# A change to a kernel

A Trainium2 kernel in raw Bass. Each change is traced through the code before it is run; then its result is given, and at the end why.

## The inputs

The reference program's inputs, by name, type and shape:

~~~text
L0_attn_X: float32 [2, 1024, 128]
L0_attn_Wq: float32 [8, 8]
L0_attn_Wk: float32 [8, 8]
L0_attn_Wv: float32 [8, 8]
L0_attn_Wo: float32 [128, 128]
L0_attn_bo: float32 [128]
L0_ffn_w_gate: float32 [128, 8]
L0_ffn_b_gate: float32 [8]
L0_ffn_W1: float32 [8, 128, 512]
L0_ffn_b1: float32 [8, 512]
L0_ffn_W2: float32 [8, 512, 128]
L0_ffn_b2: float32 [8, 128]
L1_attn_W_attn: float32 [128, 384]
L1_attn_b_attn: float32 [384]
L1_attn_W_proj: float32 [128, 128]
L1_attn_b_proj: float32 [128]
L1_attn_bias_table: float32 [32, 16]
L1_ffn_W_gate: float32 [128, 8]
L1_ffn_b_gate: float32 [8]
L1_ffn_W1: float32 [8, 128, 128]
L1_ffn_b1: float32 [8, 128]
L1_ffn_W2: float32 [8, 128, 128]
L1_ffn_b2: float32 [8, 128]
L2_attn_Wq: float32 [128, 128]
L2_attn_bq: float32 [128]
L2_attn_Wk: float32 [128, 128]
L2_attn_bk: float32 [128]
L2_attn_Wv: float32 [128, 128]
L2_attn_bv: float32 [128]
L2_attn_Wo: float32 [128, 128]
L2_attn_bo: float32 [128]
L2_ffn_w_gate: float32 [352, 128]
L2_ffn_w_up: float32 [352, 128]
L2_ffn_w_down: float32 [128, 352]
L3_attn_ln_w: float32 [128]
L3_attn_ln_b: float32 [128]
L3_attn_Wh: float32 [128, 512]
L3_attn_bh: float32 [512]
L3_attn_Wqk: float32 [128, 128]
L3_attn_bqk: float32 [128]
L3_attn_qk_w: float32 [4, 128]
L3_attn_qk_b: float32 [4, 128]
L3_attn_rel_table: float32 [32]
L3_attn_Wout: float32 [256, 128]
L3_attn_bout: float32 [128]
L3_ffn_attn_mask: bool [512, 512]
L3_ffn_Wg: float32 [128, 16]
L3_ffn_Wq: float32 [16, 128, 64]
L3_ffn_bq: float32 [16, 64]
L3_ffn_Wkv: float32 [16, 128, 128]
L3_ffn_bkv: float32 [16, 128]
L3_ffn_Wo: float32 [16, 64, 128]
L3_ffn_bo: float32 [128]
L3_ffn_ln_g: float32 [128]
L3_ffn_ln_b: float32 [128]
~~~

## The kernel

This version passes the check below. Parts that the changes do not touch are left out, as marked.

~~~python
from contextlib import ExitStack
import numpy as np
import concourse.bass as bass
from concourse import mybir
F32 = mybir.dt.float32
BF16 = mybir.dt.bfloat16
I32 = mybir.dt.int32
ALU = mybir.AluOpType
ACT = mybir.ActivationFunctionType
AX = mybir.AxisListType
P = 128
BATCH = 2
# ... lines 13 to 16 left out
HEADS = 16
# ... lines 18 to 26 left out
QUAD = 4
NQUAD = BATCH * HEADS // QUAD
# ... lines 29 to 33 left out
HALF = P // 2
REACH = 112
NEARBY = HALF + REACH
# ... lines 37 to 45 left out
EARLY = [34, 39, 44, 49, 64]
class Order:
# ... lines 48 to 52 left out
    def settle(self):
        if self.base is None:
# ... lines 55 to 69 left out
def front_phase(nc, S, name, layer, xn, loads=None):
    with nc.cleanup_on_exit(), ExitStack() as ctx:
# ... lines 72 to 75 left out
        first = loads is not None
# ... lines 77 to 104 left out
        def _(pe):
# ... lines 106 to 109 left out
            for c in range(CHUNKS + 1):
# ... lines 111 to 118 left out
                if k < 0:
                    continue
# ... lines 121 to 149 left out
        def _(act):
# ... lines 151 to 160 left out
            def middle(j):
# ... lines 162 to 166 left out
            for c in range(CHUNKS + 1):
# ... lines 168 to 171 left out
                if k < 0:
                    continue
                for side in range(2):
# ... lines 175 to 181 left out
                    if j >= 1:
                        middle(j - 1)
            middle(2 * CHUNKS - 1)
# ... lines 185 to 190 left out
        def _(dve):
            own = Order(nc, ctx, dve, f"{name}_dve")
            nc.vector.memset(eps[:], LN_EPS).then_inc(eps_set, 1)
            if first:
                for i in range(2):
                    own.done(nc.vector.memset(S.wfp[352 - 2 * P:P, (3 * i + 2) * P:(3 * i + 3) * P], 0.0))
                for q in range(6, NQUAD + 1):
# ... lines 198 to 322 left out
def router(S):
    at = 6 * P
    place = {}
    for n, cols in (("pick", NT * EXPERTS), ("rank", NT * EXPERTS), ("count", EXPERTS), ("blocks", EXPERTS), ("end", EXPERTS),
# ... lines 327 to 342 left out
def load_first_pass(eng, S, causal, q, pr, jj):
# ... lines 344 to 347 left out
    if causal:
        dmas.append(eng.dma_start(S.bias_a[64 * jj:64 * (jj + 1), buf, pr, :], S.hankel(q * QUAD + (2 * pr + jj), PARTS)))
    return dmas
def unit_columns(unit, causal):
    return (512 * unit[2], min(512 * (unit[2] + 1), (unit[1] + 1) * P)) if causal else (0, SEQ)
def first_pass_starts(uses, groups, lows, causal):
    n = len(uses)
    cost = [0.3 if type(u) is str else 0.2 + np.ptp(unit_columns(u, causal)) / 1000 for u in uses]
    total = sum(cost)
    before = np.cumsum([0] + cost * 3) / total
    width = np.array([512 - lo for lo in lows])
    begun = np.concatenate([[0], np.cumsum(width) / width.sum()])
    second = [h for h, kt in groups].index(1)
    rows = LATENCY[causal]
    ahead = max(before[uses.index("turn") + 1] + rows, before[n + uses.index("late") + 1] + rows - begun[second])
# ... lines 363 to 383 left out
def attention_phase(nc, S, name, causal, loads=(), weights=None, sort=False):
    HTILES = BT // 2
    units = [(pr, qt, k, jj) for h in range(2) for pr in range(2) for qt in range(HTILES * h, HTILES * (h + 1))
             for k in range(1 + h if causal else 1) for jj in range(2)]
    uses = units[:2] + ["late"] + units[2:18] + ["turn"] + units[18:]
    USES = len(uses)
    LATE, TURN = uses.index("late"), uses.index("turn")
    NM, WIDE = (4, 512) if causal else (2, SEQ)
    groups = [(h, kt) for h in range(2) for kt in range(4 * h + 4 if causal else BT)]
    lows = [max(kt * P - 512 * h, 0) if causal else 0 for h, kt in groups]
    starts = first_pass_starts(uses, groups, lows, causal)
    G = len(groups)
    opening = EARLY + starts[len(EARLY):] if causal else starts
# ... lines 397 to 399 left out
    layer = 1 if causal else 0
    tiles_from = NQUAD * USES + 1
    tile_every = (starts[0] - (tiles_from - NQUAD * USES)) // BT
    A_DMA, B_DMA = (96, 176) if causal else (64, 112)
    AROWS, BROWS = (ROWS + BT, SROWS + BT) if causal else (ROWS, SROWS)
    COLS = HALF if causal else P
    assert G % 2 == 0 and starts[0] < USES + LATE
    with nc.cleanup_on_exit(), ExitStack() as ctx:
# ... lines 408 to 410 left out
        if causal:
# ... lines 412 to 416 left out
        if weights is not None:
# ... lines 418 to 438 left out
        if sort:
            E = EXPERTS
            R = router(S)
# ... lines 442 to 464 left out
        def _(sp):
            def load_a(q, pr):
                for jj in range(2):
                    for dma in load_first_pass(sp, S, causal, q, pr, jj):
                        dma.then_inc(a_loaded[pr], 16)
            def load_b(q, buf):
# ... lines 471 to 478 left out
                if causal:
# ... lines 480 to 499 left out
            ahead = causal
# ... lines 501 to 508 left out
            for q in range(NQUAD):
                if q:
                    sp.wait_ge(m_empty, NM + q * USES + (LATE + 1))
# ... lines 512 to 522 left out
                sp.wait_ge(m_empty, NM + q * USES + (TURN + 1))
# ... lines 524 to 527 left out
                if q + 1 == NQUAD:
# ... lines 529 to 536 left out
            sp.wait_ge(m_empty, NM + NQUAD * USES + 1)
            load_rows(NQUAD - 1, 1)
            if sort:
# ... lines 540 to 547 left out
        def _(pool):
# ... lines 549 to 556 left out
            def add_bias():
                if sort:
# ... lines 559 to 562 left out
            def reach(q, use):
                pool.wait_ge(m_full, q * USES + use)
# ... lines 565 to 574 left out
            def slots():
                order = Order(nc, ctx, pool, f"{name}_slots")
                over_t = lambda a: a.unsqueeze(1).to_broadcast([P, NT, E])
                count, blocks, end, first, rank = (R[n] for n in ("count", "blocks", "end", "first", "rank"))
                order.step(nc.gpsimd.tensor_scalar(count, count, MAGIC, None, ALU.add))
                order.step(nc.gpsimd.tensor_scalar(blocks, count, MAGIC, None, ALU.subtract))
                order.step(nc.gpsimd.tensor_copy(end, blocks))
                for e in range(1, E):
                    order.step(nc.gpsimd.tensor_tensor(end[:, e:e + 1], end[:, e - 1:e], blocks[:, e:e + 1], ALU.add))
                nc.gpsimd.tensor_tensor(first, end, blocks, ALU.subtract).then_inc(ends_ready, 1)
# ... lines 585 to 592 left out
            def load_sorted(first, end):
                pool.dma_start(S.sorted[:, first:end, :], S.sorted_dram.rearrange("(b p) c -> p b c", p=P)[:, first:end, :]
# ... lines 595 to 614 left out
            if not sort:
                add_bias()
                for q in range(NQUAD - 1):
# ... lines 618 to 665 left out
            pool.wait_ge(sums_loaded, 16 * (NQUAD - 1))
            pool.wait_ge(rows_moved, 16 * QUAD * (NQUAD - 3))
        @block.tensor
        def _(pe):
            def transpose_maxima(n, units_done, quads_done, h):
                pe.wait_ge(m_empty, max(NM + units_done, n + 1))
                if quads_done and causal:
# ... lines 673 to 675 left out
            def a_use(q, use):
                bank = (q * USES + use) % NM
                if q == 0 and use == LATE:
                    return
                if uses[use] in ("late", "turn"):
                    late = uses[use] == "late"
                    transpose_maxima(q * USES + use, q * USES + (use - 2), q if late else 0, 1 if late else 0)
                    yield
                    return
                pr, qt, k, jj = uses[use]
                if (qt, jj) == (0, 0):
                    if q:
                        pe.wait_ge(a_loaded[pr], A_DMA * q)
                    else:
                        pe.wait_ge(S.first_loaded[pr], A_DMA)
                pe.wait_ge(m_empty, q * USES + (use + 1))
                left, right = unit_columns(uses[use], causal)
                rows, mine = slice(64 * jj, 64 * jj + AROWS), slice(64 * jj, 64 * (jj + 1))
                turn = S.anti[mine, 64 * (1 - jj):64 * (2 - jj)]
                for lo in range(left, right, 512):
                    hi = min(lo + 512, right)
                    at = [qt * P + COLS * c for c in range(P // COLS)]
                    near = [(max(n - REACH, lo), min(n + HALF, hi)) if causal else (0, 0) for n in at]
                    for c, (first, end) in enumerate(near):
                        last = nc.tensor.matmul(mbank[COLS * c:COLS * (c + 1), bank, lo - left:hi - left],
                                                S.a_still[rows, q % 2, pr, at[c]:at[c] + COLS],
                                                S.a_moving[rows, q % 2, pr, lo:hi],
                                                start=True, stop=first >= end)
                    yield
                    for c, (first, end) in enumerate(near):
                        if first < end:
                            shift = REACH - at[c]
                            last = nc.tensor.matmul(mbank[COLS * c:COLS * (c + 1), bank, first - left:end - left], turn,
                                                    bias_a[mine, q % 2, pr, first + shift:end + shift], start=False, stop=True)
                    yield
                last.then_inc(m_full, 2 if (q, use) == (0, LATE - 1) else 1)
            def scores(q, g, j, buf):
                h, kt = groups[g]
                s = g * QUAD + j
                pr, jj = j // 2, j % 2
                if kt == 0:
                    pe.wait_ge(rows_loaded[h], q * 64 + 64)
                step = q * STEPS + s
                pe.wait_ge(p_full, step + (NE if s == 0 and (STEPS - 1) % NE == 0 else 1))
                lo = lows[g]
                rows, mine = slice(64 * jj, 64 * jj + BROWS), slice(64 * jj, 64 * (jj + 1))
                turn = S.anti[mine, 64 * (1 - jj):64 * (2 - jj)]
                near = causal and kt >= 4 * h - 1
                for c in range(P // COLS):
                    at = kt * P + COLS * c
                    last = nc.tensor.matmul(ebank[COLS * c:COLS * (c + 1), s % NE, lo:512],
                                            S.b_still[rows, buf, pr, at:at + COLS], S.b_moving[rows, buf, h, pr, lo:512],
                                            start=True, stop=not near)
                yield
                for part in range(PARTS if near else 0):
                    for c in range(2):
                        at = kt * P + HALF * c - 512 * h
                        first, end = max(at, 0), min(at + NEARBY, 512)
                        if first < end:
                            last = nc.tensor.matmul(ebank[HALF * c:HALF * (c + 1), s % NE, first:end], turn,
                                                    bias_b[mine, buf, pr, part, first - at:end - at],
                                                    start=False, stop=part == PARTS - 1)
                    yield
                last.then_inc(e_full, 1)
            def values(q, g, buf):
                h, kt = groups[g]
                if kt == 0:
                    pe.wait_ge(acc_empty, q * 2 + (h + 1))
                pe.wait_ge(p_full, q * STEPS + (g * QUAD + QUAD + NE))
                lo = lows[g]
                for j in range(QUAD):
                    last = nc.tensor.matmul(acc[32 * j:32 * (j + 1), lo:512], slot_v[:, buf, j, kt, :],
                                            probs[:, g % 2, j, lo:512], start=kt == 0,
                                            stop=g + 1 == G or groups[g + 1][0] != h)
                last.then_inc(p_empty, 1)
            def issue(*steps):
                steps = list(steps)
                while steps:
                    steps = [s for s in steps if next(s, True) is None]
            def turn(q):
                buf = q % 2
                pe.wait_ge(b_loaded[buf], q // 2 * B_DMA + B_DMA)
                for g in range(G):
                    at = starts if q else opening
                    n, end = q * USES + at[g], q * USES + at[g + 1]
                    middle = (n + end) // 2
                    if causal:
                        issue(scores(q, g, 0, buf), scores(q, g, 1, buf))
                        issue(first_pass(n, middle))
                        issue(scores(q, g, 2, buf))
                        previous(q, g)
                        issue(scores(q, g, 3, buf))
                        issue(first_pass(middle, end))
                    else:
                        issue(scores(q, g, 0, buf))
                        issue(scores(q, g, 1, buf))
                        issue(first_pass(n, middle))
                        issue(scores(q, g, 2, buf))
                        previous(q, g)
                        issue(scores(q, g, 3, buf))
                        issue(first_pass(middle, end))
            def previous(q, g):
                if g:
# ... lines 779 to 787 stand in the diff
                    elif n >= tiles_from and (n - tiles_from) % tile_every == 0 and (n - tiles_from) // tile_every < BT:
                        projected((n - tiles_from) // tile_every)
                        yield
            def projected(t):
                n = tiles_from + t
                pe.wait_ge(m_empty, NQUAD * USES + max(t + 2, NM + 1))
                pe.wait_ge(divided, 1)
                project_tile(nc, S, layer, t, mbank[:, n % NM, 0:P]).then_inc(m_full, 1)
            def bias_rows(side):
                if side == 0:
                    pe.wait_ge(table_loaded, 32)
                    pe.wait_ge(rel_filled, 1)
                to = ebank[0:HEADS, NE - 1, 0:W] if side else acc[0:HEADS, 0:W]
                nc.tensor.matmul(to, rel, table[:, side * W:(side + 1) * W], start=True, stop=True).then_inc(rows_full, 1)
            pe.sem_inc(p_empty, 2)
            pe.wait_ge(zeroed, 1)
            if sort:
                for side in range(2):
                    issue(first_pass(10 * side, 10 * side + 10))
                    bias_rows(side)
            issue(first_pass(20 if sort else 0, opening[0]))
            for q in range(NQUAD):
                turn(q)
            values(NQUAD - 1, G - 1, (NQUAD - 1) % 2)
        @block.scalar
        def _(act):
            nc.scalar.preload_act_table(ACT.Exp)
            for k in range(CHUNKS // BATCH):
                for side in range(2):
                    for dma in store_split(act, S, k, side, OTHERS):
                        dma.then_inc(S.stored[k], 16)
            if sort:
                act.wait_ge(rows_full, 1)
                nc.scalar.copy(brow, acc[0:HEADS, 0:W]).then_inc(acc_empty, 1)
                act.sem_inc(p_full, NE - 1)
                act.wait_ge(rows_full, 2)
                nc.scalar.copy(bparts[:, 3, :], ebank[0:HEADS, NE - 1, 0:W]).then_inc(p_full, 1)
            else:
                act.sem_inc(p_full, NE)
                act.sem_inc(acc_empty, 1)
            act.wait_ge(m_empty, NM + (TURN + 1))
            for dma in load_maxima(act, 0, 0, 1):
                dma.then_inc(rows_loaded[0], 16)
            def copy_out(n):
                q, h = divmod(n, 2)
                end = max(g for g in range(G) if groups[g][0] == h)
                act.wait_ge(p_empty, q * G + (end + 3))
                nc.scalar.copy(S.vo[:, q, 512 * h:512 * (h + 1)], acc[:]).then_inc(acc_empty, 1)
            for q in range(NQUAD):
                for g, (h, kt) in enumerate(groups):
                    act.wait_ge(p_empty, q * G + (g + 1))
                    for j in range(QUAD):
                        s = g * QUAD + j
                        act.wait_ge(e_full, q * STEPS + (s + 1))
                        if kt == 0 and j == 3 and q + h:
                            copy_out(2 * q + h - 1)
                        nc.scalar.activation(probs[:, g % 2, j, lows[g]:512], ebank[:, s % NE, lows[g]:512],
                                             ACT.Exp).then_inc(p_full, 1)
            copy_out(2 * NQUAD - 1)
        @block.vector
        def _(dve):
            dve.sem_inc(m_empty, NM)
            nc.vector.memset(negmax[:], 0.0).then_inc(zeroed, 1)
            if sort:
                nc.vector.memset(rel[BUCKETS:BUCKETS + 1, :], 1.0).then_inc(rel_filled, 1)
            dve.wait_ge(zeroed, 1)
            def split(index, number, loads, bank, h):
                dve.wait_ge(m_full, index)
                if loads is not None:
                    dve.wait_ge(rows_loaded[h], loads)
                src = mbank[0:2 * BT, bank, 0:P]
                nc.vector.tensor_copy(mparts[:, h, 0, :], src).then_inc(part_ready, 1)
                dve.wait_ge(part_ready, number)
                nc.vector.tensor_tensor(mparts[:, h, 1, :], src, mparts[:, h, 0, :],
                                        ALU.subtract).then_inc(m_empty, 1)
            def invert():
                dve.wait_ge(sums_loaded, 16 * BQ)
                nc.vector.reciprocal(inverse[:], S.sums[:]).then_inc(inverted, 1)
            def quad(q, loaded, earlier):
                for use, what in enumerate(uses):
                    if use == TURN + 3 and q == BQ + 2:
                        invert()
                    index = q * USES + (use + 1)
                    if what == "late":
                        if q:
                            split(index, q * 2, q * 64 - 64 if earlier else None, (index - 1) % NM, 1)
                    elif what == "turn":
                        split(index, q * 2 + 1, q * 64 if loaded else None, (index - 1) % NM, 0)
                    else:
                        pr, qt, k, jj = what
                        dve.wait_ge(m_full, index)
                        at = jj * BT + pr * HTILES + qt % HTILES
                        to = negmax2 if k else negmax[:, qt // HTILES, :]
                        left, right = unit_columns(what, causal)
                        nc.vector.tensor_reduce(to[:, at:at + 1], mbank[:, (index - 1) % NM, 0:right - left],
                                                AX.X, ALU.max, negate=True
                                                ).then_inc(m_empty, 2 if (q, use) == (0, LATE - 1) else 1)
                if causal:
                    dve.wait_ge(m_empty, NM + (q + 1) * USES)
                    nc.vector.tensor_tensor(negmax[:, 1, :], negmax[:, 1, :], negmax2[:], ALU.min
                                            ).then_inc(combined, 1)
            for q in range(NQUAD):
                quad(q, q >= 1, q >= 2)
            split(NQUAD * USES + 1, NQUAD * 2, NQUAD * 64 - 64, NQUAD * USES % NM, 1)
            if sort:
# ... lines 893 to 895 left out
                order.step(nc.vector.tensor_tensor(R["past"], numbers.unsqueeze(2).to_broadcast([P, NB, E]),
                                                   R["end"].unsqueeze(1).to_broadcast([P, NB, E]), ALU.is_ge))
# ... lines 898 to 921 left out
            if weights is not None:
# ... lines 923 to 938 left out
            def add_tiles(first, end):
                for t in range(first, end):
# ... lines 941 to 946 left out
            if weights is not None:
# ... lines 948 to 954 left out
            dve.wait_ge(m_empty, NM + NQUAD * USES + 1 + BT)
# ... lines 956 to 958 left out
def experts_and_projection(nc, S, name):
    BETWEEN = [9, 12, 15, 18]
    YB = 6
    with nc.cleanup_on_exit(), ExitStack() as ctx:
# ... lines 963 to 973 left out
        bank = lambda n, k: ctx.enter_context(nc.psum_tensor(f"{name}_{n}", [P, k, 512], F32))
        tp, hp, yp = bank("tp", 1), bank("hp", 2), bank("yp", 1)
        pr = bank("pr", 2)
        (turned, x_ready, h_full, h_done, y_full, raw_ready, y_ready, tokens_ready, summed, w_ready,
         sums_loaded, rows_moved, inverted, inverse_stored, inverses_loaded, divided, product, added) = (
            sem(n) for n in ("turned", "x_ready", "h_full", "h_done", "y_full", "raw_ready", "y_ready",
                             "tokens_ready", "summed", "w_ready", "sums_loaded", "rows_moved", "inverted", "inverse_stored",
                             "inverses_loaded", "divided", "product", "added"))
# ... lines 982 to 988 left out
        def _(pe):
# ... lines 990 to 1012 left out
            def project(i):
# ... lines 1014 to 1017 left out
                project_tile(nc, S, 0, BT + i, pr[:, i % 2, 0:P]).then_inc(product, 1)
# ... lines 1019 to 1047 left out
        def _(dve):
# ... lines 1049 to 1060 left out
            def project(i):
                dve.wait_ge(product, i + 1)
# ... lines 1063 to 1109 left out
        def _(sp):
            gather_sums(sp, S, NQUAD - 1).then_inc(sums_loaded, 16)
            for dma in gather_rows(sp, S, NQUAD - 1):
# ... lines 1113 to 1127 left out
def moe_phase(nc, S, name, w1, b1, w2, b2):
# ... lines 1129 to 1135 left out
    with nc.cleanup_on_exit(), ExitStack() as ctx:
# ... lines 1137 to 1149 left out
        sums_loaded, rows_moved, inverted, inverse_stored, inverses_loaded, divided, product, projected = (
            sem(n) for n in ("sums_loaded", "rows_moved", "inverted", "inverse_stored", "inverses_loaded", "divided", "product",
# ... lines 1152 to 1171 left out
        def _(pe):
# ... lines 1173 to 1196 left out
            def project(k):
# ... lines 1198 to 1203 left out
                last.then_inc(product, 1)
# ... lines 1205 to 1215 left out
        def _(act):
            for i, (c, e) in enumerate(pairs):
# ... lines 1218 to 1222 left out
                if c == 0:
                    continue
# ... lines 1225 to 1257 left out
        def _(sp):
            gather_sums(sp, S, NQUAD - 1).then_inc(sums_loaded, 16)
            for dma in gather_rows(sp, S, NQUAD - 1):
# ... lines 1261 to 1272 left out
        def _(dve):
# ... lines 1274 to 1317 left out
            for i, (c, e) in enumerate(pairs):
# ... lines 1319 to 1329 left out
                if i in PROJECT:
                    k = PROJECT.index(i)
                    part = S.x[:, BT + CT * k:BT + CT * (k + 1), :]
                    dve.wait_ge(product, k + 1)
# ... lines 1334 to 1353 left out
def fp4_steps(nc, own, src, out, blocks, tmp):
# ... lines 1355 to 1360 left out
    own.step(V.tensor_reduce(big, wide(src), AX.X, ALU.max, apply_absolute_value=True))
# ... lines 1362 to 1368 left out
    if out is None:
# ... lines 1370 to 1373 left out
def second_phase(nc, S, name):
    F = 352
    FC = [(0, P), (P, P), (2 * P, F - 2 * P)]
    G = 2
    NG = NT // G
    W = CT * P
    HALF = NT * P // 2
    with nc.cleanup_on_exit(), ExitStack() as ctx:
# ... lines 1382 to 1417 left out
        bank = lambda n, b: ctx.enter_context(nc.psum_tensor(f"{name}_{n}", [P, b, 512], F32))
# ... lines 1419 to 1421 left out
        (eps_set, ones_set, var_ready, std_ready, xn_ready, tp_full, tp_empty, q_full, q_expo, q_relu, q_ready, k_full,
         z_ready, k_expo, k_relu, k_ready, v_full, v_ready, kv_full, kv_taken, state_ready, biased, xu_ready, xq_ready,
         o_full, den_ready, r_ready, y_ready, y_turned, y_copied, product, moved, lifted, x_left,
         gu, siluted, h_ready, rounded, hq_ready, h_turned, h_copied, down, added) = (
            sem(n) for n in (
# ... lines 1427 to 1429 left out
                "r_ready", "y_ready", "y_turned", "y_copied", "product", "moved", "lifted", "x_left", "gate_up", "silu", "h_ready",
# ... lines 1431 to 1438 left out
        def _(pe):
# ... lines 1440 to 1513 left out
            def project_y(g):
# ... lines 1515 to 1520 left out
                last.then_inc(product, 1)
# ... lines 1522 to 1585 left out
        def _(act):
# ... lines 1587 to 1614 left out
            def take_y(g):
                act.wait_ge(y_turned, g + 1)
                if g >= 2:
                    act.wait_ge(product, g - 1)
# ... lines 1619 to 1685 left out
        def _(dve):
# ... lines 1687 to 1759 left out
            def move(g):
                dve.wait_ge(product, g + 1)
# ... lines 1762 to 1815 left out
            def measure(first, end):
                dve.wait_ge(added, end)
                for t in range(first, end):
                    own.done(V.bn_stats(stats[:, t, :], S.x[:, t, :]))
                own.settle()
                for t in range(first, end):
# ... lines 1822 to 1862 left out
        bank = lambda n, k: ctx.enter_context(nc.psum_tensor(f"{name}_{n}", [P, k, 512], F32))
# ... lines 1864 to 2152 left out
def tile_masks():
    i = np.arange(SEQ)
    mine = i[None, :] // P == np.arange(BT)[:, None]
    second = i[None, :] % P >= HALF
    return np.stack([(mine & second).astype(np.float32), np.where(mine & ~second, NEG, 0.0).astype(np.float32)], axis=1)
# ... lines 2158 to 2170 left out
    earlier = i[:, None] // GROUP < i[None, :] // GROUP
# ... lines 2172 to 2242 left out
    S.first_stored = nc.alloc_semaphore(f"first_stored_{layer}")
    S.stored = [nc.alloc_semaphore(f"stored{k}_{layer}") for k in range(CHUNKS)]
    S.first_loaded = [nc.alloc_semaphore(f"first_loaded{pr}_{layer}") for pr in range(2)]
def network(nc, I, out, layers=(0, 1, 2, 3)):
    with ExitStack() as ctx:
        sb = lambda n, s, d=F32: ctx.enter_context(nc.sbuf_tensor(n, s, d))
        S = Store()
        S.x = sb("x", [P, NT, P])
        S.xn = sb("xn", [P, NT, P])
        S.xnT = sb("xnT", [P, TOK])
        S.ident = sb("ident", [P, P])
        S.anti32 = sb("anti32", [P, P])
        S.anti = sb("anti", [P, P], BF16)
        S.b_row = sb("b_row", [P, 6, P])
        S.b2col = sb("b2col", [P, 1])
        S.same_head = sb("same_head", [P, P])
        S.head_of = sb("head_of", [P, HEADS])
        S.wfp = sb("wfp", [P, 6 * P + 352])
        S.bqk_raw = sb("bqk_raw", [P, 2])
        S.bqk = sb("bqk", [P, 2])
        S.wt0 = sb("wt0", [P, 3, P])
        S.wot = sb("wot", [P, 4, P])
        S.gate_w = sb("gate_w", [P, 2, EXPERTS])
        S.gate_b = sb("gate_b", [P, 2, EXPERTS])
        S.falling = sb("falling", [P, EXPERTS])
        S.b1 = sb("b1", [P, EXPERTS])
        S.ranks = sb("ranks", [P, 3 * P + 2 * EXPERTS + NT + NB])
        S.slot = sb("slot", [P, NT], I32)
        S.expert_at = sb("expert_at", [P, NB], I32)
        S.b2_1 = sb("b2_1", [EXPERTS, P])
        S.w_dram = nc.dram_tensor("w_rows", (EXPERTS, TOK), F32).ap()
        S.quad_mask = sb("quad_mask", [P, 2, P])
        S.lin_mask = sb("lin_mask", [P, P])
        S.table3 = sb("table3", [BUCKETS, 2 * P])
        S.rel3 = sb("rel3", [BUCKETS, 1])
        S.wh3 = sb("wh3", [P, 4 * P])
        S.wqk3 = sb("wqk3", [P, P])
        S.wo3 = sb("wo3", [P, 2, P])
        S.bh3 = sb("bh3", [P, HIDDEN])
        S.col3 = sb("col3", [P, 3])
        S.ln3 = sb("ln3", [P, 2])
        S.row3 = sb("row3", [P, 3, P])
        S.aff3_raw = sb("aff3_raw", [P, 8])
        S.aff3 = sb("aff3", [P, 8])
        S.row3_dram = nc.dram_tensor("row3_dram", (1, 2 * P), F32).ap()
        S.bv = S.b_row[:, 2, :]
        stack = nc.dram_tensor("stack", (BATCH, P, NP_, 2, SEQ), BF16)
        S.trow = nc.dram_tensor("trow", (BATCH * HEADS, PARTS + 1, P + NEAR), BF16)
        S.stack = stack.ap()
        S.stack_heads = S.stack.rearrange("b (h d) n s t -> (b h) (d n) (s t)", h=HEADS)
        def hankel(n, part):
            at = S.trow.ap()[bass.ds(n, 1)].offset
            W = P + NEAR
            if part is None:
                return bass.AP(S.trow, at + P - HALF, [[1, HALF], [W, PARTS], [1, NEARBY]])
            return bass.AP(S.trow, at + part * W + NEAR - NEARBY, [[1, HALF], [1, NEARBY]])
        S.hankel = hankel
        first_half = ctx.enter_context(ExitStack())
        early = lambda n, s, d=F32: first_half.enter_context(nc.sbuf_tensor(n, s, d))
        S.vo = early("vo", [P, NQUAD + 1, SEQ])
        S.a_still = early("a_still", [P, 2, 2, SEQ], BF16)
        S.a_moving = early("a_moving", [P, 2, 2, SEQ], BF16)
        S.b_still = early("b_still", [P, 2, 2, SEQ], BF16)
        S.b_moving = early("b_moving", [P, 2, 2, 2, 512], BF16)
        S.wa1 = early("wa1", [P, 3 * P])
        S.inverse_dram = nc.dram_tensor("inverses", (HEADS * SEQ,), F32).ap()
        S.sums = early("sums", [P, P])
        S.heads_out = early("heads_out", [P, 2, P])
        S.sorted_dram = nc.dram_tensor("sorted_rows", (NB * P, ROW), F32).ap()
        S.spread_dram = nc.dram_tensor("spread_rows", (TOK + NB * P, P), F32).ap()
        S.expert_rows = I["expert_rows"]
        S.empty_rows = I["empty_rows"][:, 0:ROW]
        layer0 = ctx.enter_context(ExitStack())
        mine = lambda n, s, d=F32: layer0.enter_context(nc.sbuf_tensor(n, s, d))
        S.xr = mine("xr", [P, NT, ROW])
        S.expert = mine("expert", [P, EXPERTS, ERW])
        S.sorted = mine("sorted", [P, NB, ROW])
        S.wqk = [[S.wt0[:, 0, :], S.wt0[:, 1, :]], [S.wa1[:, 0:P], S.wa1[:, P:2 * P]]]
        S.wv = [S.wt0[:, 2, :], S.wa1[:, 2 * P:3 * P]]
        S.buckets, S.bias_table, S.tile_masks = I["buckets"], I["L1_attn_bias_table"], I["tile_masks"]
        if 0 in layers:
            with nc.cleanup_on_exit(), ExitStack() as both:
# ... lines 2325 to 2329 left out
                attention_phase(nc, S, "a0", False, late_loads(S, I), sort=True)
            experts_and_projection(nc, S, "m0")
        layer0.close()
        S.w1_1 = early("w1_1", [P, EXPERTS, P])
        S.w2_1 = early("w2_1", [P, EXPERTS, 1, P])
        S.logit = early("logit", [P, NT, EXPERTS])
        S.w = early("w", [P, NT, EXPERTS])
# ... lines 2337 to 2347 left out
        S.mv3 = sb("mv3", [P, NT, 2])
        S.std3 = sb("std3", [P, 2, NT])
        S.eps3 = sb("eps3", [P, 2])
# ... lines 2351 to 2395 left out
~~~

## The check

Each version is built for the chip and then run in the instruction-level simulator with its race detector on. The run must end, and the outputs must be finite and agree with the reference within bounds. A version can fail by a data race, a semaphore race, a deadlock, NaN or inf, wrong values, a read of memory that it has not written, or a refusal by the build. The simulator fills memory that was never written with NaN and refuses most reads of bytes that still belong to an earlier tile.

## Change 1, to the kernel above

~~~diff
--- before.py
+++ after.py
@@ -779,9 +779,20 @@
                     values(q, g - 1, q % 2)
                 elif q:
                     values(q - 1, G - 1, (q - 1) % 2)
+            def product(n):
+                return n < NQUAD * USES and type(uses[n % USES]) is tuple
             def first_pass(n, end):
+                second = None
                 for n in range(n, end):
-                    if n < NQUAD * USES:
+                    if n == second:
+                        continue
+                    if causal and n + 1 < end and product(n) and product(n + 1):
+                        second = n + 1
+                        pair = [a_use(n // USES, n % USES), a_use(second // USES, second % USES)]
+                        while pair:
+                            pair = [unit for unit in pair if next(unit, True) is None]
+                            yield
+                    elif n < NQUAD * USES:
                         yield from a_use(n // USES, n % USES)
                     elif n == NQUAD * USES:
                         transpose_maxima(n, n, NQUAD, 1)
~~~

### Trace

1. The diff has one hunk, in the tensor engine's code of `attention_phase`. It adds a helper `product(n)` and rewrites `first_pass`: when `causal`, two neighbouring real units n and n+1 in the same segment are advanced alternately instead of one after the other. It touches `mbank` banks n % NM and (n+1) % NM, the semaphores `m_empty`, `m_full` and `a_loaded`, and the place of each unit's instructions on the PE queue. The non-causal phase keeps the old path.

2. Sizes. `groups` uses `4 * h + 4` key tiles and 512-wide halves, so causal BT is 8 and HTILES 4. The h=0 units number 2·4·1·2 = 16 and the h=1 units 2·4·2·2 = 32, 48 in all. `uses = units[:2] + ["late"] + units[2:18] + ["turn"] + units[18:]` gives USES = 50, LATE = 2, TURN = 19. Units 18 to 47 stand at uses 20 to 49, so there jj = 0 falls on even uses. NM is 4.

3. Is the helper well formed? `type(uses[n % USES]) is tuple` rejects "late" and "turn". `for n in range(n, end)` evaluates the range first, and `second` is skipped by `if n == second: continue`. `product` is a local name inside the PE function; the printed attention code on PE uses no semaphore of that name. No new operand appears in any matmul.

4. The order made by one pair. `a_use` emits its waits and main matmuls, yields, emits the bias matmuls, yields, then runs `last.then_inc(m_full, ...)`. A pair therefore queues: main(n), main(n+1), bias(n), bias(n+1). In the third round the increments are attached to whatever `last` is in each unit. Attaching late does no harm in itself, because the increment belongs to the instruction object.

5. Can the second unit's wait block the first? Unit n+1 waits for `m_empty >= n + 2`. The count starts at NM = 4 and the vector engine adds one per use, so this needs n-2 uses reduced, which are uses 0 to n-3. None of them is unit n, whose `m_full` is still pending. No cycle from the banks.

6. Do the two open accumulations disturb each other? They lie in banks n % 4 and (n+1) % 4, which differ. The Trainium skill's PSUM page states that a `first_mm` matmul clears bits only in the bank that contains its output, on the quadrants written. The `start=True` of unit n+1 leaves unit n's partial sum alone, so the bias of n still accumulates correctly.

7. Which instruction is `last`? The bias loop reassigns it only under `if first < end`. If a unit has no near columns, `last` stays the main matmul. Suspicion: could unit n+1 lack a bias while unit n has one? Then n+1's `m_full` increment would sit on an instruction queued before bias(n).

8. Near ranges from `(max(n - REACH, lo), min(n + HALF, hi))`, with REACH 112 and HALF 64:
   - qt=4, k=0: at = 512, 576, range 0 to 512, giving (400, 512) and (464, 512). Not empty.
   - qt=5, k=0: at = 640, 704, giving (528, 512) and (592, 512). Both empty.
   - qt=6 and 7, k=0: further out, empty.
   - k=1: lo = 512. For qt=5, (528, 704) and (592, 768). Not empty.

   The dangerous pair is (qt, k=1, jj=1) followed by (qt+1, k=0, jj=0). For pr=1 these are units 35/36, 39/40 and 43/44, at uses 37/38, 41/42 and 45/46; for pr=0 uses 21/22, 25/26 and 29/30. Aligned pairs share qt and k, so they are harmless; the first of a dangerous pair is always odd.

9. Segments for the causal phase. The opening call is `first_pass(20 if sort else 0, opening[0])`, with opening[0] = 34 from EARLY. Without sorting it pairs 0-1, skips past 2, pairs 3-4 to 17-18, handles 19 alone, then pairs 20-21 to 32-33. All are aligned. Use 1's increment by 2 falls on its own bias matmul, after use 0's bias. No fault here.

10. Turn q=0, g=0: n=34, end=39, middle=36. Pairs 34-35 and 36-37, then 38 alone. Still aligned.
    g=1: n=39, end=44, middle=(39+44)//2 = 41. The first segment pairs 39-40, units (1,5,0,1) and (1,5,1,0): 39 has no bias and 40 has one, so their increments keep their order. The second segment is 41 to 44 and pairs 41-42, then handles 43 alone.

11. Uses 41 and 42 are units 39 = (1,5,1,1) and 40 = (1,6,0,0), the pair of step 8. The queue is main(41) into bank 1, main(42) into bank 2, bias(41) into bank 1. Use 42 has no bias matmul, so its `m_full` increment is on main(42). Use 41's is on its last bias matmul, behind it.

12. Counts. Uses 0 to 40 bring `m_full` to 41 (use 1 adds two to cover the absent LATE use). The skill's tensor engine page says that matmuls complete in program order, so main(42) finishes before bias(41) and raises `m_full` to 42. The vector engine handles use 41 with `index = 42` and `dve.wait_ge(m_full, index)`. That wait opens on main(42)'s increment.

13. `nc.vector.tensor_reduce(... mbank[:, (index - 1) % NM, 0:right - left] ...)` then reads bank 41 % 4 = 1, while bias(41) writes columns 528-512 = 16 up to 256 of the same bank. No other wait stands between them. `m_empty` orders only the next tenant, and the increment of bias(41) is what use 42's reduction waits for. The read and write are unordered. The PSUM page also makes a TensorE write and a VectorE read of one bank and quadrant a collision error.

14. Is it instead a semaphore race? Both increments come from PE in a fixed order, so which one meets the wait is determined; it is just the wrong one. The fault lies in the memory access. A consequence could be maxima without the bias, but the unordered access is met first.

15. Remaining places. Later quads use `starts`, whose computation is partly left out, so their alignment is not decided. The pair use 49 / use 0 of the next quad has bias on both; its moved `a_loaded` wait depends on left-out loader lines. Neither changes the finding.

16. Weighing: the misplaced increment is certain in quad 0, group 1, from printed EARLY values. No earlier fault was found, and no deadlock follows from the bank counts. The forecast is that the race detector will report the vector engine's reduction of use 41's `mbank` bank against that use's bias matmuls.

Verdict before the run: it fails with a data race (chance of passing: 4 in 100).

### Result

The version failed with a data race.

~~~text
PsumBankConflict: PSUM bank conflict (core 0): DVE READ(a1_mbank) and the earlier PE WRITE(a1_mbank) both use PSUM bank 1, partitions 0-31, and nothing orders them: the earlier instruction is PE instruction #2107 and engine DVE is only synchronized with PE instructions through #2106.
Prior Instruction I-8249 :  PE Matmult out=[dt.float32@a1_mbank_set+528:[[2048, 64], [1, 176]]] in=[dt.bfloat16@bias_a_set+45232:[[704, 64], [1, 176]], dt.bfloat16@anti_set+8192:[[128, 64], [1, 64]]] start_tensor_calc=False stop_tensor_calc=True tile_size=(64, 64) tile_position=(64, 0) 
Current Instruction I-14237 : DVE TensorReduce wait:S[a1_m_full]>=42 out=[dt.float32@a1_negmax2_set+13:[[16, 128], [1, 1]]] in=[dt.float32@a1_mbank_set+512:[[2048, 128], [1, 256]]] op=AluOpType.max axis=AxisListType.X negate=True  update:S[a1_m_empty]++1
~~~

## Trying a fix

Steps 8 and 11 to 13 found this. PE #2107, the bias matmul of use 41, still writes bank 1 when `a1_m_full>=42` opens on use 42's main matmul, #2106. Pairs should start at jj = 0, so both units share qt, k and bias ranges.

~~~diff
--- before.py
+++ after.py
@@ -787,5 +787,5 @@
                     if n == second:
                         continue
-                    if causal and n + 1 < end and product(n) and product(n + 1):
+                    if causal and n + 1 < end and product(n) and product(n + 1) and uses[n % USES][3] == 0:
                         second = n + 1
                         pair = [a_use(n // USES, n % USES), a_use(second // USES, second % USES)]
~~~

Segment 41 to 44 now emits use 41 alone and pairs 42 with 43. In every pair both units have bias matmuls or neither has, so their increments stay in unit order in all quads, whatever `starts` holds. The a_loaded wait stands only in a first unit, hence never inside an open pair. The second unit's earlier bank wait needs only uses before the pair. The left-out loader lines leave a small risk. Chance of passing: 93 in 100.

The patched version passed the check.

The run bears out the ordering of the increments; the patched version was not run on a chip. The patch cures the fault. It gives up the overlap at split segments: uses 39, 40 and 41 now go singly, where 39/40 was a harmless pair. "The bias matmul of use 41" is inexact: there are two, and #2107 is the first, with 176 columns from 528. The other, from 592, was exposed too.

## Why change 1 failed

The rule comes from the code: the reduction of use n waits only for an `m_full` count, so the increment that brings the count there must be queued after all of that use's matmuls. Increments in unit order, each behind its own unit's matmuls, ensure this. Before the change `yield from a_use` finished one unit, bias included, before the next unit's main matmuls.

A chip is exposed too (not run): the PSUM page makes a TensorE write with a VectorE read on one bank and quadrant a collision with wrong data.

The trace in hindsight. The forecast was right. Step 7 decided it, by asking whether n+1 could lack a bias while n has one; steps 8 to 13 follow it through, and the message agrees: `negmax2` offset 13 is 8 + 4 + 1, that is jj=1, pr=1, qt=5.

The result settles step 14's doubt: the checker names a bank conflict, not a semaphore race. Step 15 left later quads and the `a_loaded` wait of the pair 49 and 0 open, and the failing run does not reach them. The patched version never pairs 49 with 0, since use 49 has jj=1.

To carry over. When two producers' matmuls are interleaved and both raise one counting semaphore, check for every possible pair that the increment which brings the count to the value the first unit's reader awaits comes after the first unit's last matmul, above all where a conditional tail is empty for one unit only.
